# A change to a kernel

A Trainium2 kernel in raw Bass. Each change is traced through the code before it is run; then its result is given, and at the end why.

## The inputs

The reference program's inputs, by name, type and shape:

~~~text
x: float32 [64, 64, 128]
ctx_1024: float32 [64, 64, 128]
g_xattn: float32 [2]
g_ffn: float32 [2]
L0_xattn_Wq: float32 [128, 128]
L0_xattn_Wk: float32 [128, 128]
L0_xattn_Wv: float32 [128, 128]
L0_xattn_Wo: float32 [128, 128]
L0_ffn_ln1_w: float32 [2, 128]
L0_ffn_ln1_b: float32 [2, 128]
L0_ffn_ln2_w: float32 [2, 128]
L0_ffn_ln2_b: float32 [2, 128]
L0_ffn_wq: float32 [2, 128, 128]
L0_ffn_wk: float32 [2, 128, 128]
L0_ffn_wv: float32 [2, 128, 128]
L0_ffn_wo: float32 [2, 128, 128]
L0_ffn_bq: float32 [2, 128]
L0_ffn_bk: float32 [2, 128]
L0_ffn_bv: float32 [2, 128]
L0_ffn_bo: float32 [2, 128]
L0_ffn_gate_w: float32 [2, 128, 8]
L0_ffn_gate_b: float32 [2, 8]
L0_ffn_e_w1: float32 [2, 8, 128, 512]
L0_ffn_e_b1: float32 [2, 8, 512]
L0_ffn_e_w2: float32 [2, 8, 512, 128]
L0_ffn_e_b2: float32 [2, 8, 128]
L1_xattn_Wi_w: float32 [8, 384]
L1_xattn_Wi_b: float32 [8]
L1_xattn_Wf_w: float32 [8, 384]
L1_xattn_Wf_b: float32 [8]
L1_xattn_gn_w: float32 [128]
L1_xattn_gn_b: float32 [128]
L1_ffn_weight_int8: int8 [128, 128]
L1_ffn_weight_scale: float32 [128, 1]
L1_ffn_bias: float32 [128]
~~~

## The kernel

This version passes the check below. Parts that the changes do not touch are left out, as marked.

~~~python
from contextlib import ExitStack
import concourse.bass as bass
from concourse import mybir
P = 128
NSEQ, SEQ, D = 64, 64, 128
TOK = NSEQ * SEQ
NT = TOK // P
SPT = P // SEQ
HEADS, HD = 16, 8
MH, MHD = 8, 16
NE, DFF = 8, 512
CH = DFF // P
BLK = 512
NB = TOK // BLK
SUB = BLK // P
LAYERS = 2
L_SCORES, L_WEIGH, L_OUT = 4, 5, 6
KM_HEADS = 4
ROWGROUPS = HEADS // KM_HEADS
VBUFS = 4
QT = 2
NCH = 4
CHT = NT // NCH
QW = QT * P
TURN = P
NTURN = (2 * TOK + (TURN - 1) * NE) // TURN
YROWS = NTURN * TURN
XBUFS = 4
PIECES = 8
COLS = 2 * NT // PIECES
STRIDE = PIECES // 2
ACT_COLS = 3
HALF_ROW = TOK // 2
ITEMS = 2 * NSEQ
QUAD = 4
QN = QUAD * SEQ
NQUAD = (ITEMS + (QUAD - 1) * NE) // QUAD
PLACES = QUAD * NQUAD
EPS = 1e-5
NEG = -1e30
MAGIC = 12582912.0
GROUP = 2
NGROUP = NT // GROUP
LAND = 3
# ... lines 45 to 51 stand in the diff
ROW_M = SEQ
ROW_A = ROW_M + TERMS * SPT
ROWS_IN = 3 * P // 4
SPREADS = TERMS * (SPT + 1)
VCOLS = 48
PAD = 96
DVE_LAST = 4
ROW0_PAIRS = 3.0
F32 = mybir.dt.float32
BF16 = mybir.dt.bfloat16
F16 = mybir.dt.float16
I8 = mybir.dt.int8
U32 = mybir.dt.uint32
I32 = mybir.dt.int32
ALU = mybir.AluOpType
ACT = mybir.ActivationFunctionType
AXX = mybir.AxisListType.X
def seen(eng, sem, value):
    if isinstance(value, int) and value <= 0:
        return
    eng.wait_ge(sem, value)
def capped(value, most):
    return min(value, most) if isinstance(value, int) else value
def arrived(t, par, each):
    return (t - par) * (each // 2) + each
def pipeline(eng, steps, n=NT, unroll=4):
    last = max(step[0] for step in steps)
    head = (last + unroll) // unroll * unroll
    def call(step, t, k):
        step[1](t, k % 2, *(k % buffers for buffers in step[2:]))
    for i in range(head):
        for step in steps:
            if i >= step[0]:
                call(step, i - step[0], i - step[0])
    with eng.Fori(head // unroll, n // unroll, 1) as turn:
        i0 = turn * unroll
        for u in range(unroll):
            for step in steps:
                call(step, i0 + (u - step[0]), u - step[0])
    for i in range(n // unroll * unroll, n + last):
        for step in steps:
# ... lines 93 to 106 left out
def chained(eng, segments, hooks=(), n=NT, unroll=4, opening=8):
# ... lines 108 to 120 left out
    def rolled(seg, begin, end):
        with eng.Fori(begin // unroll, end // unroll, 1) as turn:
            i0 = turn * unroll
# ... lines 124 to 141 left out
def build(nc, A, out):
    with ExitStack() as ctx:
# ... lines 144 to 200 left out
        before = sb("before", [NSEQ, NSEQ])
# ... lines 202 to 221 left out
        ctx_dup = sb("ctx_dup", [P, DUPS, D])
# ... lines 223 to 227 left out
        v17 = sb("v17", [P, DUPS, MH * (MHD + 1) + VCOLS])
# ... lines 229 to 244 left out
        probs = work[:, 2048:4096].rearrange("p (b n) -> p b n", b=2)
# ... lines 246 to 305 left out
        ctil = probs[:, :, 512:1024]
# ... lines 307 to 334 left out
        ps_s3 = ps_s[:, :].rearrange("p (r n) -> p r n", r=2)
        ps_xa3 = ps_xa[:, :].rearrange("p (r n) -> p r n", r=2)
        names = """weights_loaded b2b_loaded ffn_w_loaded pool_const setup_t setup_copied dve_setup
        bn_done stat_link vare_ready rstd_ready xn_ready xt_ready xts_ready ctx_used
        log_ready scores_begun proj_ready v_proj k_ready qk_ready kbd_ready vbd_ready scores_ready max_ready shifted_ready probs_ready
        pt_ready pts_ready yt_ready yts_ready o_ready recip_ready y_ready outp_ready x_updated bias_added
# ... lines 341 to 344 left out
        csum_ps gi_ready lsig_ready gate_step at_ps mt_ps nm_ready a_ready d_ready ctil_ready qcopy_ready col_ready sum_ready cent_ready sqsum_ready gained emd_ready
# ... lines 346 to 348 left out
        S = {n: sem(n) for n in names.split()}
# ... lines 350 to 374 left out
        NORM1 = MLSTM + ACT_GROUPS * SUB
        FIRST, EARLY = NT // 4, 20
        CH_CROSS, CH_CROSS2, CH_EARLY, CH_LATE, CH_PRE0, CH_SELF1 = range(6)
        CH_PRE1, CH_M0, CH_M1, CH_N0, CH_N1 = (CH_SELF1 + NGROUP + k for k in range(5))
        AT_MEANS, AT_ROOT, AT_RSTD = NT - 2, NT - 1, NT
        AT_MEANS2, AT_ROOT2, AT_RSTD2 = NT + 7, NT + 8, NT + 9
        ATT = {"x": 0, 0: NT, 1: 2 * NT, "m": 3 * NT}
# ... lines 382 to 395 left out
        XD = (NB - ACT_GROUPS) * SUB
# ... lines 397 to 440 left out
        def _(sp):
            x3 = x_res[:, :].rearrange("p (t d) -> p t d", d=D)
            def x_load(q):
                a, b = q * (NT // 4), (q + 1) * (NT // 4)
                sp.dma_start(x3[:, a:b, :], x_v[:, a:b, :]).then_inc(x_loaded[q], 16)
            def late_loads(k):
                for dst, src in small_loads[k * LATE_EACH:(k + 1) * LATE_EACH]:
                    sp.dma_start(dst, src).then_inc(S["late_loaded"], 16)
            def ctx_load(base):
                def fn(t, par):
                    seen(sp, S["ctx_used"], base + t - 1)
                    sp.dma_start(ctx_in[:, par, :], ctx_v[bass.ds(t, 1), :, :].rearrange("a p d -> p (a d)")
                                 ).then_inc(ctx_loaded[par], 16)
                return fn
            def dup_load(t, par, slot):
                seen(sp, S["vb16_ready"], t + 1 - DUPS)
                sp.dma_start(ctx_dup[:, slot, :], ctx_v[bass.ds(t, 1), :, :].rearrange("a p d -> p (a d)")
                             ).then_inc(dup_loaded[slot], 16)
            def keep_terms(g):
                for j in range(TERMS):
                    sp.wait_ge(S["gate_step"], SPLIT(g) - 2 * (TERMS - 1 - j))
                    sp.dma_start(am_d[g, :, j, :, :, :].rearrange("p b s n -> p (b s n)"),
                                 terms[:, g, j, :, :].rearrange("p b n -> p (b n)")).then_inc(term_kept[j], 16)
            def spread(g, n):
                sp.wait_ge(filled[g], FILL0 + 32)
                keep_terms(g)
                for j in range(n):
                    sp.wait_ge(term_kept[j], KEPT[j] + 16 * (g + 1))
                    spread_term(sp, g, j, am_spread[g])
            def expert_load(l):
                sp.dma_start(w1[:, :, :], A["L0_ffn_e_w1"][l, :, :, :].rearrange("e d f -> d e f")
                             ).then_inc(S["ffn_w_loaded"], 16)
                sp.dma_start(w2[:, :, :, :], A["L0_ffn_e_w2"][l, :, :, :].rearrange("e (c p) d -> p e c d", p=P)
                             ).then_inc(S["ffn_w_loaded"], 16)
            first_ctx = ctx_load(0)
            x_load(0)
            first_ctx(0, 0)
            first_ctx(1, 1)
            for q in range(1, 4):
                x_load(q)
            for t in range(2, 2 * SUB):
                first_ctx(t, t % 2)
                late_loads(t - 2)
            sp.dma_start(b2b[:, :, :], A["L0_ffn_e_b2"][0:1, :, :].to_broadcast([P, NE, D])
                         ).then_inc(S["b2b_loaded"], 16)
            with sp.Fori(SUB, NT // 2, 1) as turn:
                for u in range(2):
                    first_ctx(turn * 2 + u, u)
            expert_load(0)
            sp.wait_ge(S["xn_ready"], PRE0 + NT)
            sp.dma_start(x_d.rearrange("(t p) d -> p t d", p=P), h_t.rearrange("p (t d) -> p t d", d=D)
                         ).then_inc(S["xa_stored"], 16)
            def turn_store(t, par, slot_):
                sp.wait_ge(S["turn_y"], t + 1)
                sp.dma_start(y_d[bass.ds(t * TURN, TURN), :], ty[:, slot_, :]).then_inc(y_stored[slot_], 16)
            pipeline(sp, [(0, turn_store, XBUFS)], NTURN)
            sp.wait_ge(S["second_done"], NT)
            for half in range(2):
                a, b = half * (NT // 2), (half + 1) * (NT // 2)
                sp.dma_start(ctx_rows[:, a * D:b * D].rearrange("p (a d) -> p a d", d=D),
                             ctx_v[a:b, :, :].rearrange("a p d -> p a d")).then_inc(ctx_loaded[half], 16)
            expert_load(1)
            sp.wait_ge(S["quad_out"], NQUAD)
            def fill_rhs(g):
                sp.dma_start(rhs_all[0:ROWS_IN, g * HALF:(g + 1) * HALF, :],
                             rhs_const[0:ROWS_IN, :, :].rearrange("p h n -> p (h n)").unsqueeze(1)
                             .to_broadcast([ROWS_IN, HALF, MH * SEQ])).then_inc(filled[g], 16)
            def fill_lhs(g):
                sp.dma_start(lhs_all[0:ROWS_IN, g * HALF * P:(g + 1) * HALF * P].rearrange("p (t c) -> p t c", c=P),
                             lhs_const[0:ROWS_IN, :].unsqueeze(1).to_broadcast([ROWS_IN, HALF, P])).then_inc(filled[g], 16)
            fill_rhs(0)
            for t in range(DUPS):
                dup_load(t, t % 2, t)
            sp.wait_ge(S["rows_ps"], NB)
            fill_lhs(0)
# ... lines 516 to 524 stand in the diff
                sp.wait_ge(S["o3_ready"], t + 1)
                sp.dma_start(out_v[bass.ds(t, 1), :, :, :].rearrange("a p v d -> p (a v) d"),
                             x_res[:, bass.ds(t * QW, QW)].rearrange("p (v d) -> p v d", v=QT)
                             ).then_inc(S["out_stored"], 16)
            pipeline(sp, [(0, store)], NT // QT)
            sp.wait_ge(S["out_stored"], 16 * (NT // QT))
        @block.gpsimd
        def _(pool):
            n = [0]
            def fresh(ins):
                n[0] += 1
                ins.then_inc(S["pool_const"], 1)
                pool.wait_ge(S["pool_const"], n[0])
            def select(ap, pattern, base, mult, cmp=ALU.is_ge, fill=0.0):
                fresh(pool.affine_select(out=ap, in_=ap, compare_op=cmp, fill=fill, base=base,
                                         pattern=pattern, channel_multiplier=mult))
            fresh(pool.memset(ident[:, :], 0.0))
            select(ident[:, :], [[-1, P]], 0, 1, ALU.not_equal, 1.0)
            fresh(pool.memset(ones_row[:, :], 1.0))
            fresh(pool.memset(wg_wide[:, :, :], 0.0))
            fresh(pool.memset(gate_wide[:, :], 0.0))
            CONSTS.append(n[0])
            def head_mask(buf, hh, hd, width, rows_):
                for part_no in range(P // rows_):
                    part = buf[part_no * rows_:(part_no + 1) * rows_, :, :]
                    fresh(pool.memset(part, 1.0))
                    select(part, [[-hd, hh], [0, width]], 0, 1)
                    select(part, [[hd, hh], [0, width]], hd - 1, -1)
            fresh(pool.memset(vst[:, :, :, :, :, :], 0.0))
            for half in range(2):
                for b in range(VBUFS):
                    fresh(pool.memset(vst[half * 64:(half + 1) * 64, b, :, :, half, HD:HD + 1], 1.0))
            CONSTS.append(n[0])
            head_mask(kmask, KM_HEADS, HD, SEQ, KM_HEADS * HD)
            def routing_constants():
                fresh(pool.memset(ident_pad[:, :], 0.0))
                select(identb[:, :], [[-1, P]], 0, 1, ALU.not_equal, 1.0)
                fresh(pool.memset(causal[:, :, :], 0.0))
                for half in range(2):
                    part = causal[half * 64:(half + 1) * 64, :, :]
                    select(part, [[0, 8], [-1, SEQ]], 0, 1, ALU.is_ge, NEG)
# ... lines 566 to 645 left out
            def kbd_after_scores(t, par):
                pool.wait_ge(S["scores_ready"], ATT[1] + t)
                kbd_step(ATT[1])(t, par)
# ... lines 649 to 661 left out
            chained(pool, [[(2, kbd_step(ATT["x"])), None], [(2, kbd_step(ATT[0])), (4, inner_step)]])
# ... lines 663 to 688 left out
            def operands(t, par, slot):
                pool.wait_ge(dup_loaded[slot], (t - slot) * (16 // DUPS) + DUP0 + 16)
                seen(pool, S["o_ready"], ATT["m"] + t + 1 - DUPS)
                seen(pool, S["scores_ready"], ATT["m"] + t - 1)
# ... lines 693 to 705 left out
            pipeline(pool, [(0, operands, DUPS), (6, gain)])
# ... lines 707 to 721 left out
        def _(act):
# ... lines 723 to 742 left out
            def evac_t(base, l, vk, both):
                def fn(t, par):
                    act.wait_ge(S["xt_ready"], TB[base] + t + 1)
                    seen(act, S["v_proj"], ATT[base] + t)
# ... lines 747 to 753 left out
            def evac_qk(base, l):
                def fn(t, par):
                    act.wait_ge(S["proj_ready"], ATT[base] + t + 1)
                    if l is None and isinstance(t, int):
                        take_over(t)
                    seen(act, S["scores_ready"], ATT[base] + t - 1)
# ... lines 760 to 771 left out
            def evac_v(base):
                def fn(t, par, slot):
                    act.wait_ge(S["v_proj"], ATT[base] + t + 1)
# ... lines 775 to 780 left out
            def exp_step(base):
                def fn(t, par):
                    act.wait_ge(S["shifted_ready"], ATT[base] + t + 1)
                    for half in range(2):
                        part = slice(512 * half, 512 * half + 512)
                        nc.scalar.activation(probs[:, par, part], shifted[:, par, part], ACT.Exp, scale=HD ** -0.5
                                             ).then_inc(S["probs_ready"], 1)
                return fn
            def evac_pt(base, half):
                def fn(t, par):
                    act.wait_ge(S["pt_ready"], 2 * ATT[base] + 2 * t + 1 + half)
                    nc.scalar.copy(probs_t[:, par, 512 * half:512 * half + 512], ps_v[:, :]).then_inc(S["pts_ready"], 1)
                return fn
            def evac_yt(base):
                def fn(t, par):
                    act.wait_ge(S["yt_ready"], ATT[base] + t + 1)
# ... lines 797 to 880 left out
            for g in range(NB):
                seq_affine(g)
                if g + 2 < NB:
                    context_copy(g + 2)
            route_exp(1, NSEQ, 1)
            nc.scalar.preload_act_table_set("gelu_and_others")
            def first_weights(t, par):
                seen(act, S["quad_hid"], t - 1)
                e = act.value_load(expert_of[0:1, bass.ds(t, 1)], min_val=0, max_val=NE - 1)
                nc.scalar.copy(w1s[:, par, :].unsqueeze(1), w1[:, bass.ds(e, 1), :])
                seen(act, S["quad_gelu"], t - 1)
                nc.scalar.copy(b1s[:, par, :], vec_t[:, bass.ds(e * CH + (14 + NE * CH), CH)]
                               ).then_inc(S["w1s_ready"], 1)
            def quad_gelu(t, par):
                act.wait_ge(S["quad_hid"], t + 1)
                seen(act, S["quad_out"], t - 1)
                for c in range(CH):
                    i = nc.scalar.activation(gels[:, par, c * QN:(c + 1) * QN], (ps_s, ps_t)[par][:, c * QN:(c + 1) * QN],
                                             ACT.Gelu, bias=b1s[:, par, c:c + 1])
                i.then_inc(S["quad_gelu"], 1)
            act.wait_ge(S["ffn_w_loaded"], 16 * 4)
            act.wait_ge(S["tables_ready"], 1)
            pipeline(act, [(2, quad_gelu), (0, first_weights)], NQUAD, 2)
            nc.scalar.preload_act_table_set("natural_log_exp_and_others")
            def m_norm(g):
                for t in range(g * SUB, (g + 1) * SUB):
                    nc.scalar.activation(tile(work, t), tile(x_res, t), ACT.Identity, bias=nbias[:, t:t + 1],
                                         scale=rstd[:, t:t + 1]).then_inc(S["xn_ready"], 1)
            def x_copy(g):
                act.wait_ge(S["xg_tr"], g + 1)
                nc.scalar.copy(h_t[:, g * BLK:(g + 1) * BLK], (ps_x, ps_a)[g % 2][:, :]).then_inc(S["xg_sb"], 1)
            row_root(CH_M0, 0, NT // 2)
            act.wait_ge(S["nbias_ready"], 3)
            m_norm(0)
            m_norm(1)
            def softplus(g):
                part = gtmp[:, g * HALF:(g + 1) * HALF, :]
                act.wait_ge(S["gate_link"], g + 1)
                nc.scalar.activation(part, part, ACT.Exp).then_inc(S["gexp_ready"], 1)
                act.wait_ge(S["gexp_ready"], g + 1)
# ... lines 921 to 932 stand in the diff
            spread_term(nc.scalar, 0, TERMS - 1, act_spread)
            def queries(t, par):
                seen(act, S["scores_ready"], ATT["m"] + t - 1)
                for h in range(2):
                    i = nc.scalar.activation(km16[:, par, :, h, :], h_t[:, bass.ds(t * P, P)].rearrange("p (s k) -> p s k", s=SPT),
                                             ACT.Copy, scale=kmask4[:, h, 0:1])
                i.then_inc(S["kbd_ready"], 1)
            def decay_exp(t, par):
                act.wait_ge(S["a_ready"], t + 1)
                seen(act, S["ctil_ready"], t - 1)
                nc.scalar.activation(probs[:, par, 0:512], ps_t[:, par * 512:(par + 1) * 512], ACT.Exp).then_inc(S["d_ready"], 1)
            def copy_col(t, par):
                act.wait_ge(S["o_ready"], ATT["m"] + t + 1)
                if isinstance(t, int) and t == 1:
                    act.wait_ge(S["mt_ps"], 2)
                    nc.scalar.activation(csum[:, :, :].rearrange("p t h -> p (t h)"), ps_v[:, 2 * P:4 * P], ACT.Exp, scale=-1.0
                                         ).then_inc(S["emd_ready"], 1)
                o = (ps_o, ps_v)[par][:, 0:MH * (MHD + 1)].rearrange("p (h d) -> p h d", h=MH)
                nc.scalar.copy(norm_col[:, bass.ds(t, 1), :].rearrange("p a h -> p (a h)").unsqueeze(2), o[:, :, MHD:MHD + 1]
                               ).then_inc(S["col_ready"], 1)
            def square(t, par):
                act.wait_ge(S["cent_ready"], t + 1)
                seen(act, S["sqsum_ready"], t - 1)
                nc.scalar.activation(squares[:, par, :], tile(h_t, t), ACT.Square).then_inc(S["square_ready"], 1)
            pipeline(act, [(4, copy_col), (1, decay_exp), (5, square), (0, queries)])
            act.wait_ge(S["gve_ready"], 1)
            inverse_root(gtmp[:, :, :], lsig[:, :, :], lsig[:, :, :], scale=1.0 / MHD).then_inc(S["gstd_ready"], 1)
            for q in range(NCHUNK):
                a, b = q * CHUNK, (q + 1) * CHUNK
                act.wait_ge(S["vare_ready"], CH_N0 - NGROUP + q + 1)
                inverse_root(rstd[:, a:b], logs[:, 0, a:b], aggr[:, a:b, 1], bias=eps_col[:, :]).then_inc(S["rstd_ready"], 1)
                act.wait_ge(S["nbias_ready"], 4 + q)
                for t in range(a, b):
                    nc.scalar.activation(tile(inner, t), tile(x_res, t), ACT.Identity, bias=nbias[:, t:t + 1],
                                         scale=rstd[:, t:t + 1]).then_inc(S["xn_ready"], 1)
            def unshift(t, par):
                act.wait_ge(S["qb_ready"], t + 1)
                seen(act, S["q8t_ps"], t - 1)
                nc.scalar.activation(q8[:, par, :], qb[:, par, :], ACT.Identity, bias=magic[:, :]
                                     ).then_inc(S["q8_ready"], 1)
# ... lines 973 to 978 left out
        def _(pe):
# ... lines 980 to 1007 left out
            def ctx_transpose(base):
                def fn(t, par):
                    seen(pe, S["vbd_ready"], ATT[base] + t - 1)
# ... lines 1011 to 1013 left out
            def transposes(base, nbase):
                def fn(t, par):
                    seen(pe, S["vbd_ready"], ATT[base] + t - 1)
# ... lines 1017 to 1019 left out
            def project(base, l):
                w = (lambda k: wx[:, k, :]) if l is None else (lambda k: wself[:, l, k, :])
                def fn(t, par):
                    pe.wait_ge(S["xts_ready"], TB[base] + t + 1)
                    if l is None and isinstance(t, int):
# ... lines 1025 to 1040 left out
            def scores(base, masked):
                def fn(t, par):
                    pe.wait_ge(S["kbd_ready"], ATT[base] + t + 1)
                    seen(pe, S["shifted_ready"], ATT[base] + t)
# ... lines 1045 to 1057 left out
                    i.then_inc(S["scores_ready"], 1)
                return fn
            def transpose_probs(base, half):
                def fn(t, par):
                    pe.wait_ge(S["probs_ready"], 2 * ATT[base] + 2 * t + 1 + half)
                    seen(pe, S["pts_ready"], 2 * ATT[base] + 2 * t + half)
                    for q in range(HEADS // 4):
                        j = HEADS // 4 * half + q
                        i = nc.tensor.transpose(ps_v[:, q * P:(q + 1) * P], probs[:, par, j * P:(j + 1) * P], ident[:, :])
                    i.then_inc(S["pt_ready"], 1)
                return fn
            def weigh(base):
                def fn(t, par, slot):
                    seen(pe, S["x_updated"], UPD[base] + t)
                    for j in range(HEADS // 2):
                        if j == HEADS // 4:
                            pe.wait_ge(S["pts_ready"], 2 * ATT[base] + 2 * t + 2)
# ... lines 1075 to 1078 left out
                    i.then_inc(S["o_ready"], 1)
                return fn
            def transpose_y(base):
                def fn(t, par):
                    pe.wait_ge(S["y_ready"], ATT[base] + t + 1)
                    nc.tensor.transpose(ps_o[:, 2 * P:3 * P], y[:, par, :], ident[:, :]).then_inc(S["yt_ready"], 1)
                return fn
            def out_project(base, l):
                def fn(t, par):
                    pe.wait_ge(S["yts_ready"], ATT[base] + t + 1)
# ... lines 1089 to 1139 left out
            def turn_second(t, par, slot_):
                pe.wait_ge(S["turn_gelu"], t + 1)
                if isinstance(t, int):
# ... lines 1143 to 1182 left out
            pe.wait_ge(S["pts_ready"], 2 * ATT[1] + 2 * NT)
# ... lines 1184 to 1224 left out
            wide = HALF + PAD // 16
            for g in range(2):
                mm(ps_t[:, 512 * g:512 * g + wide * 16].rearrange("p (t n) -> p t n", n=16), ones_row[:, :],
                   rows[:, R_GI:R_GI + 16].unsqueeze(1).to_broadcast([1, wide, 16]), True, False)
            pe.wait_ge(S["quad_added"], NQUAD)
            for b in range(NB):
                seen(pe, S["rows_added"], b - 1)
                for k in range(SUB):
                    c = (b * SUB + k) * P
                    i = nc.tensor.transpose(ps_s3[:, b % 2, k * P:(k + 1) * P], inner[:, c:c + P], ident[:, :])
                i.then_inc(S["rows_ps"], 1)
                context_gates(b)
            def x_group(g):
                if g < ACT_GROUPS:
                    pe.wait_ge(S["xn_ready"], MLSTM + (g + 1) * SUB)
                else:
                    pe.wait_ge(S["xd_ready"], (g + 1 - ACT_GROUPS) * SUB)
                seen(pe, S["xg_sb"], g - 1)
                for q in range(SUB):
                    i = nc.tensor.transpose((ps_x, ps_a)[g % 2][:, q * P:(q + 1) * P], xw8[:, g, q * P:(q + 1) * P],
                                            ident[:, :])
                i.then_inc(S["xg_tr"], 1)
            def x_gates(g):
                pe.wait_ge(S["xg_sb"], g + 1)
                for t in range(g * SUB, (g + 1) * SUB):
                    i = gate_product(t, tile(h_t, t), 0)
                return i
            x_group(0)
            x_group(1)
            def flat(a, g):
                return a[:, g * HALF:(g + 1) * HALF, :].rearrange("p t h -> p (t h)")
            def turn_inputs(g):
                pe.wait_ge(S["gi_ready"], g + 1)
                nc.tensor.transpose(ps_o[:, g * P:(g + 1) * P], flat(gates_i, g), ident[:, :]).then_inc(S["at_ps"], 1)
            def turn_forgets(g):
                pe.wait_ge(S["lsig_ready"], g + 1)
                nc.tensor.transpose(ps_v[:, g * P:(g + 1) * P], flat(lsig, g), ident[:, :]).then_inc(S["csum_ps"], 1)
            def turn_maxes(g):
                pe.wait_ge(S["nm_ready"], g + 1)
                nc.tensor.transpose(ps_v[:, (2 + g) * P:(3 + g) * P], nm_t[:, g, :], ident[:, :]).then_inc(S["mt_ps"], 1)
# ... lines 1265 to 1271 stand in the diff
                    i.then_inc(S["gates_ps"], 1)
                if g + 2 < NB:
                    x_group(g + 2)
            i.then_inc(S["gates_ps"], 1)
            turn_inputs(1)
            turn_maxes(0)
            keep_streaming(12)
            turn_forgets(1)
            def decay_step(t, par):
                if isinstance(t, int) and t in (0, 7):
                    if t == 0:
                        pe.wait_ge(act_spread, SPREAD_ACT + 16 * (SPT + 1))
                    pe.wait_ge(am_spread[t // 7], STORED[2 + t // 7] + 16 * (SPREADS - (SPT + 1 if t == 0 else 0)))
                seen(pe, S["d_ready"], t - 1)
                mm(ps_t[:, par * 512:(par + 1) * 512], lhs_all[0:ROWS_IN, bass.ds(t * P, P)],
                   rhs_all[0:ROWS_IN, bass.ds(t, 1), :].rearrange("p a n -> p (a n)")).then_inc(S["a_ready"], 1)
            def scores16(t, par):
                pe.wait_ge(S["qcopy_ready"], t + 1)
                pe.wait_ge(S["kbd_ready"], ATT["m"] + t + 1)
                seen(pe, S["ctil_ready"], t - 1)
                pe.sem_inc(S["scores_begun"], 1)
                for s in range(SPT):
                    for r in range(2):
                        h_ = slice(64 * r, 64 * r + 64)
                        i = mm((ps_s3, ps_xa3)[par][64 * s:64 * s + 64, r, 0:4 * SEQ], qts[h_, par, s * SEQ:(s + 1) * SEQ],
                               km16[h_, par, s, :, :].rearrange("p h k -> p (h k)"))
                i.then_inc(S["scores_ready"], 1)
            def weigh16(t, par, slot):
                if isinstance(t, int) and t == 3:
                    pe.wait_ge(S["emd_ready"], 1)
                pe.wait_ge(S["ctil_ready"], t + 1)
                pe.wait_ge(S["vb16_ready"], t + 1)
                seen(pe, S["cent_ready"], t - 1)
                pe.sem_inc(S["scores_begun"], 1)
                if isinstance(t, int) and t == 1:
                    turn_maxes(1)
                for h in range(MH):
                    for s in range(SPT):
                        r = slice(64 * s, 64 * s + 64)
                        a = h * (MHD + 1)
                        i = mm((ps_o, ps_v)[par][r, a:a + VCOLS], ctil[r, par, h * SEQ:(h + 1) * SEQ], v17[r, slot, a:a + VCOLS])
                i.then_inc(S["o_ready"], 1)
            pipeline(pe, [(3, weigh16, DUPS), (0, decay_step), (1, scores16)], unroll=8)
# ... lines 1315 to 1333 left out
        def _(dve):
# ... lines 1335 to 1362 left out
            def row_rstd(k, a=0, b=NT, twice=False, bias=False):
                c = slice(a, b)
                dve.wait_ge(S["rstd_ready"], k + 1)
                if twice or bias:
                    V.scalar_tensor_tensor(nbias[:, c], mean[:, c], -1.0, rstd[:, c], ALU.mult, ALU.mult
                                           ).then_inc(S["nbias_ready"], 1)
            def row_stats(k, need):
                row_means(k, need)
                row_rstd(k)
# ... lines 1372 to 1376 left out
            def norm_step(src, base, tb, scale):
                def fn(t, par):
                    if isinstance(t, int):
# ... lines 1380 to 1383 left out
            def max_step(base):
                def fn(t, par):
                    dve.wait_ge(S["scores_ready"], ATT[base] + t + 1)
# ... lines 1387 to 1389 left out
            def shift_step(base):
                def fn(t, par):
                    dve.wait_ge(S["max_ready"], ATT[base] + t + 1)
# ... lines 1393 to 1397 left out
            def y_step(base):
                def fn(t, par):
                    dve.wait_ge(S["o_ready"], ATT[base] + t + 1)
                    o3_ = ps_o[:, 0:HEADS * (HD + 1)].rearrange("p (h d) -> p h d", h=HEADS)
                    V.reciprocal(recip[:, par, :].unsqueeze(2), o3_[:, :, HD:HD + 1]).then_inc(S["recip_ready"], 1)
                    dve.wait_ge(S["recip_ready"], ATT[base] + t + 1)
# ... lines 1404 to 1407 left out
            def add_step(base, dst, scale):
                def fn(t, par):
                    dve.wait_ge(S["outp_ready"], ATT[base] + t + 1)
# ... lines 1411 to 1548 left out
            def turn_weights(t, par, slot_):
                if isinstance(t, int):
# ... lines 1551 to 1582 left out
            row_rstd(CH_CROSS, 0, FIRST)
# ... lines 1584 to 1589 left out
            chained(dve, [attention("x", x_res, x_res, CROSS, rstd, coef[:, 0:1]),
                          attention(0, x_res, inner, SELF0, rstd_twice, 1.0)],
                    {1: lambda: x_sums(FIRST, FIRST + 6), 2: lambda: x_sums(FIRST + 6, FIRST + 12),
                     3: lambda: x_sums(FIRST + 12, FIRST + 18), 4: lambda: x_sums(FIRST + 18, NT),
                     5: lambda: row_means(CH_CROSS2, NT, FIRST, NT), 7: lambda: row_rstd(CH_CROSS2, FIRST, NT),
                     9: small_weights,
                     AT_MEANS: lambda: row_means(CH_EARLY, NT + EARLY, 0, EARLY, True),
                     AT_RSTD: lambda: row_rstd(CH_EARLY, 0, EARLY, True),
                     AT_MEANS2: lambda: row_means(CH_LATE, 2 * NT, EARLY, NT, True),
                     AT_RSTD2: lambda: row_rstd(CH_LATE, EARLY, NT, True)})
# ... lines 1600 to 1678 left out
                dve.wait_ge(S["hs_ready"], 2)
                for q in range(1, 4):
                    residual(q)
                dve.wait_ge(S["place_link"], k[0])
                dve.wait_ge(S["place_ps"], 3)
                link(V.tensor_copy(inner[:, :].rearrange("p (q i) -> p q i", i=SEQ),
                                   ps_x[:, 2 * PLACES:2 * PLACES + NSEQ].unsqueeze(2).to_broadcast([P, NSEQ, SEQ])))
                dve.wait_ge(S["tables_ready"], 1)
            make_tables()
            def add_quad(t, par):
                q = [dve.value_load(col_of[0:1, bass.ds(QUAD * t + g, 1)], min_val=0, max_val=TOK + QN - SEQ)
                     for g in range(QUAD)]
                dve.wait_ge(S["quad_out"], t + 1)
                seen(dve, S["quad_added"], t)
                for g in range(QUAD):
                    i = V.scalar_tensor_tensor(inner_all[:, bass.ds(q[g], SEQ)], (ps_o, ps_v)[par][:, g * SEQ:(g + 1) * SEQ],
                                               place_w[:, bass.ds(QUAD * t + g, 1)], inner_all[:, bass.ds(q[g], SEQ)],
                                               ALU.mult, ALU.add)
                i.then_inc(S["quad_added"], 1)
            pipeline(dve, [(0, add_quad)], NQUAD, 2)
            dve.wait_ge(S["quad_added"], NQUAD)
            def add_rows(b):
                dve.wait_ge(S["rows_ps"], b + 1)
                c = slice(b * BLK, (b + 1) * BLK)
                V.scalar_tensor_tensor(x_res[:, c], ps_s3[:, b % 2, :], tg[:, 2:3], x_res[:, c], ALU.mult, ALU.add
                                       ).then_inc(S["rows_added"], 1)
            def block_sums(b):
                dve.wait_ge(S["rows_added"], b + 1)
                for t in range(b * SUB, (b + 1) * SUB):
                    V.bn_stats(stats[:, t, :], tile(x_res, t)).then_inc(S["bn_done"], 1)
            def m_norm(g):
                for t in range(g * SUB, (g + 1) * SUB):
                    V.tensor_scalar(tile(work, t), tile(x_res, t), mean[:, t:t + 1], rstd[:, t:t + 1],
                                    ALU.subtract, ALU.mult).then_inc(S["xd_ready"], 1)
            def m_bias(g):
                if g < ACT_GROUPS:
                    dve.wait_ge(S["xn_ready"], MLSTM + (g + 1) * SUB)
                else:
                    dve.wait_ge(S["xd_ready"], (g + 1 - ACT_GROUPS) * SUB)
                xg3 = x_res[:, g * BLK:(g + 1) * BLK].rearrange("p (t d) -> p t d", d=D)
# ... lines 1719 to 1739 stand in the diff
            def gate_step(i):
                steps[0] += 1
                i.then_inc(S["gate_step"], 1)
                dve.wait_ge(S["gate_step"], steps[0])
            def gates_in(g):
                t_ = slice(g * HALF, (g + 1) * HALF)
                dve.wait_ge(S["gates_ps"], g + 1)
                both = ps_t[:, 512 * g:512 * g + HALF * 16].rearrange("p (t k h) -> p t k h", k=2, h=MH)
                V.tensor_copy(gf[:, t_, :], both[:, :, 1, :]).then_inc(S["gates_sb"], 1)
                dve.wait_ge(S["gates_sb"], g + 1)
                V.scalar_tensor_tensor(gtmp[:, t_, :], gf[:, t_, :], -1.0, gf[:, t_, :], ALU.mult, ALU.min
                                       ).then_inc(S["gate_link"], 1)
                V.tensor_copy(gi[:, t_, :], both[:, :, 0, :]).then_inc(S["gi_ready"], 1)
            def log_gates(g):
                t_ = slice(g * HALF, (g + 1) * HALF)
                dve.wait_ge(S["gln_ready"], g + 1)
                V.scalar_tensor_tensor(lsig[:, t_, :], gf[:, t_, :], 0.0, gtmp[:, t_, :], ALU.min, ALU.subtract
                                       ).then_inc(S["lsig_ready"], 1)
            def running(g):
                dve.wait_ge(S["csum_ps"], g + 1)
                gate_step(V.tensor_tensor_scan(cs_t, again[:, 0, :], ps_v[:, g * P:(g + 1) * P], 0.0, ALU.mult, ALU.add))
                dve.wait_ge(S["at_ps"], g + 1)
                gate_step(V.tensor_tensor(am[:, 0, :], ps_o[:, g * P:(g + 1) * P], cs_t, ALU.subtract))
                gate_step(V.tensor_tensor_scan(am[:, 1, :], again[:, 1, :], am[:, 0, :], 0.0, ALU.add, ALU.max))
            def split_terms(g):
                value = am
                for j in range(TERMS):
                    gate_step(V.tensor_copy(terms[:, g, j, :, :], value))
                    if j < TERMS - 1:
                        gate_step(V.tensor_tensor(rest, value, terms[:, g, j, :, :], ALU.subtract))
# ... lines 1770 to 1799 stand in the diff
                V.tensor_reduce(head_sum[:, par, :], o[:, :, 0:MHD], AXX, ALU.add).then_inc(S["sum_ready"], 1)
                dve.wait_ge(S["sum_ready"], t + 1)
                V.scalar_tensor_tensor(tile(h_t, t).rearrange("p (h d) -> p h d", h=MH),
                                       head_sum[:, par, :].unsqueeze(2).to_broadcast([P, MH, MHD]), -1.0 / MHD,
                                       o[:, :, 0:MHD], ALU.mult, ALU.add).then_inc(S["cent_ready"], 1)
            def square_sum(t, par):
                dve.wait_ge(S["square_ready"], t + 1)
                V.tensor_reduce(lsig[:, bass.ds(t, 1), :].rearrange("p a h -> p (a h)"),
                                squares[:, par, :].rearrange("p (h d) -> p h d", h=MH), AXX, ALU.add
                                ).then_inc(S["sqsum_ready"], 1)
            pipeline(dve, [(2, ctil_step), (4, centre), (6, square_sum)])
            def head_norms():
                k = [0]
                def link(i):
                    k[0] += 1
                    i.then_inc(S["gn_link"], 1)
                    dve.wait_ge(S["gn_link"], k[0])
                def flat(a):
                    return a[:, :, :].rearrange("p t h -> p (t h)")
                dve.wait_ge(S["col_ready"], NT)
                col = flat(norm_col)
                link(V.tensor_scalar(col, col, 0.25, None, ALU.mult))
                link(V.scalar_tensor_tensor(col, col, -1.0, col, ALU.mult, ALU.max))
                dve.wait_ge(S["emd_ready"], 1)
                link(V.tensor_tensor(col, col, flat(csum), ALU.max))
                link(V.tensor_scalar(col, col, 1e-6, 4.0, ALU.add, ALU.mult))
                link(V.tensor_tensor(col, col, col, ALU.mult))
                dve.wait_ge(S["sqsum_ready"], NT)
                V.scalar_tensor_tensor(flat(lsig), col, EPS * MHD, flat(lsig), ALU.mult, ALU.add
                                       ).then_inc(S["gve_ready"], 1)
                dve.wait_ge(S["gstd_ready"], 1)
                w = CHUNK * D
                def apply(q):
                    part = gtmp[:, q * CHUNK:(q + 1) * CHUNK, :].rearrange("p t h -> p (t h)")
                    y3 = h_t[:, q * w:(q + 1) * w].rearrange("p (n d) -> p n d", d=MHD)
                    link(V.tensor_tensor(y3, y3, part.unsqueeze(2).to_broadcast([P, CHUNK * MH, MHD]), ALU.mult))
                    V.tensor_tensor(x_res[:, q * w:(q + 1) * w], x_res[:, q * w:(q + 1) * w], h_t[:, q * w:(q + 1) * w], ALU.add
                                    ).then_inc(S["x_updated"], 1)
                def quarter_means(q):
                    dve.wait_ge(S["bn_done"], 5 * NT + (q + 1) * CHUNK)
                    for t in range(q * CHUNK, (q + 1) * CHUNK):
# ... lines 1841 to 1908 left out
~~~

## The check

Each version is built for the chip and then run in the instruction-level simulator with its race detector on. The run must end, and the outputs must be finite and agree with the reference within bounds. A version can fail by a data race, a semaphore race, a deadlock, NaN or inf, wrong values, a read of memory that it has not written, or a refusal by the build. The simulator fills memory that was never written with NaN and refuses most reads of bytes that still belong to an earlier tile.

## Change 1, to the kernel above

~~~diff
--- before.py
+++ after.py
@@ -45,7 +45,8 @@
 LEAD = GROUP + LAND
 AHEAD = GROUP + 5
 RING = 8
-ACT_GROUPS = 3
+LATE_BIAS = {3: 6, 5: 7}
+ACT_GROUPS = 4
 HALF = NT // 2
 DUPS = 4
 TERMS = 3
@@ -516,9 +517,13 @@
             fill_lhs(1)
             fill_rhs(1)
             spread(0, TERMS - 1)
+            for u in range(DUPS // 2):
+                dup_load(DUPS + u, u % 2, u)
             sp.wait_ge(act_spread, SPREAD_ACT + 16 * (SPT + 1))
             spread(1, TERMS)
-            with sp.Fori(1, NT // DUPS, 1) as turn:
+            for u in range(DUPS // 2, DUPS):
+                dup_load(DUPS + u, u % 2, u)
+            with sp.Fori(2, NT // DUPS, 1) as turn:
                 for u in range(DUPS):
                     dup_load(turn * DUPS + u, u % 2, u)
             def store(t, par):
@@ -921,12 +926,14 @@
                 nc.scalar.activation(part, part, ACT.Ln, bias=1.0).then_inc(S["gln_ready"], 1)
             x_copy(0)
             m_norm(2)
+            x_copy(1)
+            m_norm(3)
             row_root(CH_M1, NT // 2, NT)
-            for g in range(1, NB - 2):
+            for g in range(2, 5):
                 x_copy(g)
             softplus(0)
-            x_copy(NB - 2)
-            x_copy(NB - 1)
+            for g in range(5, NB):
+                x_copy(g)
             softplus(1)
             act.wait_ge(filled[0], FILL0 + 32)
             act.wait_ge(term_kept[TERMS - 1], KEPT[TERMS - 1] + 16)
@@ -1265,7 +1272,6 @@
             for g in range(NB):
                 if g == NB - 3:
                     turn_inputs(0)
-                if g == NB - 2:
                     turn_forgets(0)
                 i = x_gates(g)
                 if g == NB // 2 - 1:
@@ -1719,21 +1725,22 @@
                 V.tensor_tensor(xg3, xg3, rowb[:, R_GNB:R_GNB + D].unsqueeze(1).to_broadcast([P, SUB, D]), ALU.add
                                 ).then_inc(S["xb_ready"], 1)
             add_rows(0)
-            for b in range(1, NB // 2 + 1):
+            for b in range(1, NB // 2):
                 add_rows(b)
                 block_sums(b - 1)
+            block_sums(NB // 2 - 1)
             row_means(CH_M0, 4 * NT + NT // 2, 0, NT // 2)
+            add_rows(NB // 2)
             add_rows(NB // 2 + 1)
+            row_rstd(CH_M0, 0, NT // 2, False, True)
             block_sums(NB // 2)
-            row_rstd(CH_M0, 0, NT // 2, False, True)
             for b in range(NB // 2 + 2, NB):
                 add_rows(b)
                 block_sums(b - 1)
             block_sums(NB - 1)
             row_means(CH_M1, 5 * NT, NT // 2, NT)
-            m_norm(ACT_GROUPS)
             row_rstd(CH_M1, NT // 2, NT)
-            for g in range(ACT_GROUPS + 1, NB):
+            for g in range(NB // 2, NB - 2):
                 m_norm(g)
             gi, gf = gates_i, gates_f
             steps = [0]
@@ -1770,30 +1777,36 @@
                         value = rest
             def stabiliser(g):
                 V.tensor_tensor(nm_t[:, g, :], cs_t, am[:, 1, :], ALU.add).then_inc(S["nm_ready"], 1)
-            gates_in(0)
-            for g in range(ACT_GROUPS):
-                m_bias(g)
-            log_gates(0)
-            m_bias(3)
-            running(0)
-            gates_in(1)
-            split_terms(0)
-            stabiliser(0)
-            m_bias(4)
-            log_gates(1)
-            m_bias(5)
-            running(1)
-            m_bias(6)
-            split_terms(1)
-            stabiliser(1)
-            m_bias(7)
-            def ctil_step(t, par):
+            def ctil_product(t, par):
                 dve.wait_ge(S["d_ready"], t + 1)
                 dve.wait_ge(S["scores_ready"], ATT["m"] + t + 1)
                 seen(dve, S["o_ready"], ATT["m"] + t - 1)
                 V.tensor_tensor(ctil[:, par, :].rearrange("p (r n) -> p r n", r=2), (ps_s3, ps_xa3)[par][:, :, 0:4 * SEQ],
                                 probs[:, par, 0:512].rearrange("p (r n) -> p r n", r=2), ALU.mult
                                 ).then_inc(S["ctil_ready"], 1)
+            def ctil_step(t, par):
+                if not isinstance(t, int) or t > 1:
+                    ctil_product(t, par)
+                if isinstance(t, int) and t in LATE_BIAS:
+                    m_bias(LATE_BIAS[t])
+            gates_in(0)
+            m_norm(NB - 2)
+            log_gates(0)
+            m_norm(NB - 1)
+            running(0)
+            split_terms(0)
+            stabiliser(0)
+            gates_in(1)
+            for g in range(3):
+                m_bias(g)
+            log_gates(1)
+            for g in range(3, 6):
+                m_bias(g)
+            running(1)
+            ctil_product(0, 0)
+            ctil_product(1, 1)
+            split_terms(1)
+            stabiliser(1)
             def centre(t, par):
                 dve.wait_ge(S["col_ready"], t + 1)
                 o = (ps_o, ps_v)[par][:, 0:MH * (MHD + 1)].rearrange("p (h d) -> p h d", h=MH)
~~~

### Trace

1. Hunks in diff order.
   - Constants: `ACT_GROUPS` goes from 3 to 4 and `LATE_BIAS` is added. This touches `NORM1`, `XD`, `xn_ready`, `xd_ready`.
   - SP: `dup_load` for t = 4, 5 goes before the `act_spread` wait, t = 6, 7 after `spread(1)`, and the loop starts at 2 (`ctx_dup`, `dup_loaded`, `vb16_ready`).
   - ACT: `m_norm(3)` is added and `x_copy(1)` moves up. `softplus(0)` follows `x_copy(4)` (`work`, `h_t`, `xg_sb`).
   - PE: `turn_forgets(0)` moves from g = 6 to g = 5 (`ps_v`, `csum_ps`).
   - DVE statistics: `block_sums`, `add_rows` and `row_rstd` are reordered. `m_norm` covers groups 4 and 5 here.
   - DVE gates: groups 6 and 7 are normalised after `gates_in(0)`. The first two products move ahead of `split_terms(1)`. `m_bias(6)` and `m_bias(7)` go into the pipeline.

2. Sizes: NT = 32, NB = 8, SUB = 4, HALF = 16, ATT["m"] = 96. ACT normalises groups 0 to 3, so `xn_ready` ends at MLSTM + 16, which is what `x_group(3)` and `m_bias(3)` ask. DVE normalises 4, 5, 6, 7, raising `xd_ready` to 4, 8, 12, 16. `x_group(4)` asks (4+1-4)*4 = 4 and `x_group(7)` asks 16. `NORM1 = MLSTM + ACT_GROUPS * SUB` and `XD = (NB - ACT_GROUPS) * SUB` follow the constant.

3. Does ACT have statistics for group 3? It reads `nbias` and `rstd` columns 12 to 15. `row_root(CH_M0, 0, NT // 2)` and `row_rstd(CH_M0, 0, NT // 2, False, True)` cover 0 to 15, and ACT waits `nbias_ready` 3. Groups 4 and 5 on DVE come after `row_rstd(CH_M1, NT // 2, NT)`, whose `rstd_ready` wait covers columns 16 to 31.

4. Statistics counts. `add_rows(0)`, then b = 1, 2, 3 with sums 0, 1, 2, then `block_sums(3)`, whose `rows_added` >= 4 is met by rows 0 to 3. Sixteen `bn_done` increments match `4 * NT + NT // 2`. Rows 4 and 5 follow, then `row_rstd`, sums 4, then rows 6 and 7 with sums 5 and 6, then sums 7. Each block occurs once. PE's `seen(pe, S["rows_added"], b - 1)` sees blocks in order. `row_rstd` needs ACT's root, which needs only the `row_means` issued above it. No cycle.

5. ACT against PE in the x stage. `x_copy(1)` needs `xg_tr` 2; PE issues `x_group(0)` and `x_group(1)` before any `x_gates`, and the latter's guard is `xg_sb` >= 0. `m_norm(3)` then frees `x_group(3)`, issued at g = 1. PE at g = 2 issues `x_group(4)` (`xd_ready` 4, `xg_sb` 3). ACT copies 2, 3, 4 and reaches `softplus(0)`, which needs `gate_link` 1. That needs `gates_ps` 1 from `x_gates(3)`, for which `xg_sb` 4 suffices. `x_group(5)` at g = 3 asks `xd_ready` 8, already raised.

6. Can DVE and PE block each other over late groups? At g = 4, `x_group(6)` asks `xd_ready` 12, from `m_norm(6)` after `gates_in(0)`, whose `gates_ps` 1 was raised at g = 3. At g = 5, `turn_forgets(0)` asks `lsig_ready` 1. `log_gates(0)` needs `gln_ready` 1, after `x_copy(4)` only, not `x_copy(5)`. Then `x_gates(5)` takes `x_copy(5)`, issued by ACT after `softplus(0)`, and `x_group(7)` takes `xd_ready` 16 from `m_norm(7)`, which precedes `running(0)`. The chain advances.

7. The move of `turn_forgets(0)` also lets `running(0)` start before PE has read `work` group 7; formerly that read was issued earlier in PE order. Would `cs_t`, `am` or `rest` overlap those bytes? Their allocation is left out, so nothing printed shows an overlap.
   As for the bank, the transpose writes `ps_v` while ACT reads `ps_x` and `ps_a` and DVE reads `ps_t`; earlier readers `add_quad` are closed by PE's `quad_added` wait.

8. Temporary reuse. `running(1)` overwrites `cs_t`, read by `stabiliser(0)`. `running(1)` first waits `csum_ps` 2. PE issues `turn_maxes(0)`, which waited `nm_ready` 1, before `turn_forgets(1)`, so the read is finished. The `gate_step` sequence stays 3, 5, 3, 5, giving 8 after split 0 and 16 after split 1, so SP's `SPLIT(g)` waits still name the same steps.

9. Early products: does `ctil_product(0, 0)` need anything behind it on DVE? It needs `d_ready` 1 and `scores_ready` 97. PE before its pipeline needs `gi_ready` 2, `nm_ready` 1 and `lsig_ready` 2, all issued earlier on DVE. `decay_step(0)` needs only group 0 spreads; SP's `spread(0, TERMS - 1)` and ACT's spread depend on split 0. ACT passes `softplus(1)` from `gates_in(1)`.
   Product 1 needs `scores16(1)`, issued at i = 2 after `decay_step(2)`, which needs `d_ready` 1. `scores16(1)` asks `qcopy_ready` 2, `kbd_ready` 98, `ctil_ready` 0. The printed waits of `operands(1)` ask `scores_ready` 96 and no group 1 data; its body is left out.
   PE meets `turn_maxes(1)` (`nm_ready` 2) at i = 4, inside `weigh16(1)`, after `scores16(1)`. So DVE reaches `stabiliser(1)` without it. The group 1 spread is wanted only by `decay_step(7)`.

10. Memory under the early products. `ctil` is `work` columns 2560 to 3071 and 3584 to 4095, groups 5 and 7. `decay_step(0)` follows all `x_group` transposes on PE, and the Trainium skill's TensorE page has MATMULs completing in program order, so `d_ready` covers those reads. `ctil_ready` 1 now frees `weigh16(0)` to write `ps_o` before split 1; the last reader of `ps_o` and `ps_v` there is `running(1)`, and each of its steps is waited for by `gate_step`. `split_terms(1)` and `stabiliser(1)` name no printed PSUM tile. `weigh16(3)` still waits `emd_ready` before writing `ps_v` again.
    The operands are the same as before, with one PSUM input in the product, which the engine allows.

11. DVE pipeline: last = 6, head = 8, so `ctil_step` gets integers 0 to 5 before the loop. Values 0 and 1 skip, 2 to 5 multiply, and `m_bias(6)` and `m_bias(7)` run at 3 and 5. Tail integers 30 and 31 multiply. `ctil_ready` reaches 32 in total. The bias waits are `xd_ready` 12 and 16, already met. Product 5 needs `weigh16(3)`, then `emd_ready` from `copy_col(1)`, which needs `turn_maxes(1)`; that is satisfied. The `x_res` addition happens in `apply`, after the pipeline. Where `xb_ready` is consumed is left out.

12. SP: t = 4, 5 wait `vb16_ready` 1 and 2. The printed waits of `operands(0)` and `operands(1)` need first dup loads and old scores only, so SP reaches `spread(1)`. t = 6, 7 wait 3 and 4; `operands(2)` needs `scores_ready` 97 and `operands(3)` needs 98, neither using `decay_step(7)`. `operands(6)` gets its load before `scores16(6)`, after split 1. The loop 2 to 7 covers t = 8 to 31, once each. Each slot keeps its own semaphore, and slot reuse follows `vb16_ready`.

13. Weighing: no cycle, miscount or unordered write appears in printed lines. The riskiest new access is the early `ctil` write over `work` groups 5 and 7, closed by `dve.wait_ge(S["d_ready"], t + 1)` behind PE order. Doubt remains over hidden aliases (step 7) and the hidden part of `operands`. The forecast is that it will pass.

Verdict before the run: it passes the check (chance of passing: 81 in 100).

### Result

The version passed the check.

## Why change 1 passed

A near version deadlocked:

~~~text
DeadlockException: Deadlock detected!
simulate(): machine quiescent with 35 timeline(s) still parked — deadlock:
  core 0 I-13089: parked on SemWait { wait: SyncWait { sync_type: semaphore, id: 242, ant_name: Some("xb_ready"), wait_mode: sem_ge_imm, wait_value: Some(8), wait_reg: None }, receive_overhead_ns: 7 }
  core 0 I-2212: parked on SemWait { wait: SyncWait { sync_type: semaphore, id: 135, ant_name: Some("x_updated"), wait_mode: sem_ge_imm, wait_value: Some(100), wait_reg: None }, receive_overhead_ns: 8 }
[cut]
~~~

From that version to this one (the hunks that bear on the fault; 5 others are left out):

~~~diff
--- before.py
+++ after.py
@@ -46,6 +46,6 @@
 AHEAD = GROUP + 5
 RING = 8
-LATE_BIAS = {3: 6, 6: 7}
-ACT_GROUPS = 3
+LATE_BIAS = {3: 6, 5: 7}
+ACT_GROUPS = 4
 HALF = NT // 2
 DUPS = 4
~~~

The easiest place to break is the bias of group 7, which the change moves into the DVE pipeline. `m_bias` is issued there only under `isinstance(t, int) and t in LATE_BIAS`, and `t` is an int only in the unrolled head and tail.

The pipeline is `[(2, ctil_step), (4, centre), (6, square_sum)]` with unroll 4, so `head` is (6 + 4) // 4 * 4 = 8. `ctil_step`, at offset 2, gets ints 0 to 5. From t = 6 on, the `Fori` passes a register expression, and the tail restarts at int 30.

`{3: 6, 5: 7}` keeps both keys inside 0 to 5. With six calls before the pipeline, `xb_ready` reaches 8.

The near version had `{3: 6, 6: 7}`. Key 6 is never an int there, so `m_bias(7)` was never emitted and `xb_ready` stopped at 7. The message shows I-13089 parked on `xb_ready` at 8. The park on `x_updated` at 100 is likely downstream: that is 96 plus the four increments of `apply`.

The rule comes from the code of `pipeline`; the message, which shows a wait for 8 that is never met but not the value reached, fits one missing increment. The other printed difference, `ACT_GROUPS`, changes which semaphore count `m_bias` waits for and not which keys of `LATE_BIAS` are reached; the five hunks left out cannot be checked here.

The trace in hindsight. The forecast was right. Step 11 decided it: `head` = 8, ints 0 to 5, and "`m_bias(6)` and `m_bias(7)` run at 3 and 5". It did not add up `xb_ready` to 8 and left its consumer open; the near run shows a wait for 8. Step 7 (aliases of `cs_t`, `am`, `rest`) and steps 9 and 12 (body of `operands`) rested on left-out lines. The pass settles these for the simulator only; a chip run is not run.

To carry over. When one-off work is hung on particular trip numbers of a software-pipelined loop, compute which trips of that stage are Python ints from the head length and the stage offset. Then total the semaphore that the one-off work raises against its final wait.
